# A change to a kernel

A Trainium2 kernel in Tile. Each change is traced through the code before it is run; then its result is given, and at the end why.

## The inputs

From the reference program:

~~~python
kernel_name = 'mk_adj_preln_d2_adj_256_86b661'
~~~

The reference program's inputs, by name, type and shape:

~~~text
x: float32 [3327, 256]
adj: float32 [3327, 3327]
L0_gnn_weight: float32 [256, 256]
L0_gnn_weight_u: float32 [4, 64, 1]
L0_gnn_weight_v: float32 [4, 64, 1]
L0_gnn_bias: float32 [1, 256]
L0_gnn_proj_w: float32 [256, 256]
L0_gnn_proj_b: float32 [256]
L1_gnn_W1: float32 [64, 256]
L1_gnn_W2: float32 [64, 64]
L1_gnn_W3: float32 [64, 256]
L1_gnn_U1: float32 [2, 256, 256]
L1_gnn_U2: float32 [2, 256, 256]
L1_gnn_ln_g: float32 [256]
L1_gnn_ln_b: float32 [256]
~~~

## The kernel

This version passes the check below. Parts that the changes do not touch are left out, as marked.

~~~python
from contextlib import ExitStack
import numpy as np
import concourse.bass as bass
import concourse.tile as tile
from concourse import mybir
from concourse.masks import make_identity
from concourse._compat import with_exitstack
FP = mybir.dt.float32
FR = mybir.dt.float32r
F8 = mybir.dt.float8e4
BF = mybir.dt.bfloat16
U32 = mybir.dt.uint32
# ... lines 13 to 16 left out
DRAM = bass.MemoryType.DRAM
P = 128
D = 256
DC = D // P
H = 4
O = D // H
# ... lines 23 to 25 left out
SLOPE = 0.2
# ... lines 27 to 45 left out
def kernel_body(
# ... lines 47 to 52 left out
    weight_u: bass.AP,
    weight_v: bass.AP,
    bias: bass.AP,
# ... lines 56 to 63 left out
    ln_b: bass.AP,
    out: bass.AP,
):
    nc = tc.nc
    N = x.shape[0]
# ... lines 69 to 75 stand in the diff
    small = ctx.enter_context(tc.tile_pool(name="small", bufs=3))
    dram = ctx.enter_context(tc.tile_pool(name="dram", bufs=1, space=DRAM))
    x1_d = dram.tile([N, D], FP, name="x1_d")
    z_d = dram.tile([N, D], FP, name="z_d")
    h_d = dram.tile([N, D], FP, name="h_d")
    r_d = dram.tile([N, D], FP, name="r_d")
    p_d = dram.tile([N, D], FP, name="p_d")
# ... lines 83 to 89 stand in the diff
    ident_r = const.tile([P, P], FR, name="ident_r")
    nc.vector.tensor_copy(ident_r, ident)
    mhalf = const.tile([P, 1], FP, name="mhalf")
    nc.vector.memset(mhalf, -0.5)
    one = const.tile([P, 1], FP, name="one")
    nc.vector.memset(one, 1.0)
    DX = D + 2
    wqk = const.tile([P, DC, 2 * DA], FP, name="wqk")
    def in_traced_order(begin):
        last = {}
        for ins in nc.cur_bb.bb.instructions[begin:]:
            if ins.engine not in ORDERED:
                continue
            if ins.engine in last:
                tc.add_manual_dep(
                    ins,
                    last[ins.engine].name,
# ... lines 107 to 111 left out
            last[ins.engine] = ins
    E = mybir.EngineType
    ORDERED = (E.PE, E.DVE, E.Activation, E.Pool)
    def move_rows(queue, dst, src, pn):
        for p0, p1 in ((0, pn // 16 * 16), (pn // 16 * 16, pn)):
            if p0 < p1:
                queue.dma_start(out=dst[p0:p1], in_=src[p0:p1])
    def row_of(pool, src, name, queue=nc.sync, tag=None):
        t = pool.tile([P, D], FP, tag=tag or name, name=name)
        queue.dma_start(out=t, in_=src.partition_broadcast(P))
        return t
    def mean_and_rstd(src, pn):
        st = small.tile([P, 6], FP, tag="ln_st", name="ln_st")
        nc.vector.bn_stats(st[:pn], src[:pn])
        mv = small.tile([P, 2], FP, tag="ln_mv", name="ln_mv")
        nc.vector.bn_aggr(mv[:pn], st[:pn])
# ... lines 128 to 134 left out
    def hi_and_lo(qk, p, i, s):
        pn, at = rows(i), centres[:, s : s + 1]
        if i == 0:
            nc.vector.tensor_reduce(at[DA:], p[DA:, :32], AX.X, ALU.add)
            nc.vector.tensor_scalar(at[DA:], at[DA:], -1.0 / 32, None, ALU.mult)
        nc.scalar.activation(qk[:, 0, :pn], p[:, :pn], AF.Identity, bias=at)
        yield
        nc.vector.scalar_tensor_tensor(
            qk[:, 1, :pn], p[:, :pn], at, qk[:, 0, :pn].bitcast(FP), ALU.add, ALU.subtract
        )
    def queries_and_keys(xt, i, s, ptag, keys):
        pn = rows(i)
        pq = ps.tile([P, P], FP, tag=ptag, name="pq", bufs=3)
        for c in range(DC):
            nc.tensor.matmul(
                pq[:, :pn], wqk[:, c, :], xt[:, c, :pn], start=(c == 0), stop=(c == DC - 1)
            )
        yield
        t = small.tile([P, 2, P], FR, tag="qk", name="qk", bufs=1)
# ... lines 154 to 158 left out
        if keys:
            take_keys(keys, t, i)
        yield
    def new_keys(pool):
        k_sb = pool.tile([2 * DA, N + 1], FR, tag="k_sb", name="k_sb")
# ... lines 164 to 199 stand in the diff
            )
    def take_keys(keys, qk, i):
        for v in range(2):
            nc.sync.dma_start(
# ... lines 204 to 212 stand in the diff
        if part == 1:
            nc.vector.tensor_scalar(
                k_sb[:, N:], mean[:, :1], mean[:, 1:], 1.0 / N, ALU.add, ALU.mult
            )
    EARLY = NT - 2
    def load_u(pool):
        u_sb = pool.tile([P, DC, 2, D], FP, name="u_sb")
# ... lines 220 to 226 left out
    for j, v in enumerate((ROOT, -ROOT, float(np.e), -1.0, FAR, -FAR)):
# ... lines 228 to 231 left out
    right = kept.enter_context(tc.tile_pool(name="right", bufs=1, side="right"))
    pq = right
    res = right.tile([P, NT, D], FP, tag="xa", name="res")
    xf0 = new_graph(right)
    keys = new_keys(right)
    first_traced = len(nc.cur_bb.bb.instructions)
    with ExitStack() as l0:
        p0 = l0.enter_context(tc.tile_pool(name="p0", bufs=1))
        pa = l0.enter_context(tc.tile_pool(name="pa", bufs=2))
        ps = l0.enter_context(tc.tile_pool(name="ps1", bufs=1, space=PSUM))
        def bank(k, shape):
            return ps.tile(shape, FP, tag=f"b{k}", name="pt")
        if NF < NT:
            nc.gpsimd.memset(res[:, NF, :], 0.0)
        def load_x(g0, g1):
            if g0 < min(g1, NF):
                nc.sync.dma_start(
                    out=res[:, g0 : min(g1, NF), :],
                    in_=x[g0 * P : min(g1, NF) * P, :].rearrange("(t p) d -> p t d", p=P),
                )
            if NF < g1:
                move_rows(nc.sync, res[:, NF, :], x[NF * P :, :], rows(NF))
        for i in range(4):
            load_x(i, i + 1)
        u_row = row_of(pa, weight_u, "u_row", nc.gpsimd, tag="qk")
        v_row = row_of(pa, weight_v, "v_row", nc.gpsimd, tag="qk")
        wcat = p0.tile([P, DC, 2, D], FP, tag="by", name="wcat")
        nc.scalar.dma_start(out=wcat[:, :, 0, :], in_=weight.rearrange("(c p) d -> p c d", p=P))
        nc.scalar.dma_start(out=wcat[:, :, 1, :], in_=proj_wt.rearrange("(c p) d -> p c d", p=P))
        load_x(4, 8)
        badd = row_of(p0, bias, "badd", nc.gpsimd)
        pb = row_of(pa, proj_b, "pb", nc.gpsimd, tag="xu")
        for g0 in range(8, NT, 4):
            load_x(g0, min(g0 + 4, NT))
        w1_sb = p0.tile([P, DC, DA], FP, name="w1_sb")
        nc.scalar.dma_start(out=w1_sb, in_=w1t.rearrange("(c p) a -> p c a", p=P))
        w2_sb = p0.tile([DA, DA], FP, name="w2_sb")
        nc.scalar.dma_start(out=w2_sb, in_=w2t)
        nc.scalar.dma_start(out=wqk[:, :, DA:], in_=w3t.rearrange("(c p) a -> p c a", p=P))
        sup = p0.tile([P, NT, D], FP, name="sup")
        cf = p0.tile([P, NT, H], FP, name="cf")
        eas = p0.tile([P, NT, H], FP, name="eas")
        mv = p0.tile([P, NT, 2], FP, name="mv")
# ... lines 275 to 281 stand in the diff
                st = small.tile([P, 6], FP, tag="ln_st", name="st")
                nc.vector.bn_stats(st, res[:, i, :])
                nc.vector.bn_aggr(mv[:, i, :], st)
            g, n = nc.gpsimd, slice(g0, g1)
            g.tensor_scalar(rs[:, n], mv[:, n, 1], EPS, None, ALU.add)
            g.tensor_tensor(rs[:, n], rs[:, n], mhalf.to_broadcast([P, g1 - g0]), ALU.pow)
            g.tensor_tensor(nmr[:, n], mv[:, n, 0], rs[:, n], ALU.mult)
            g.tensor_scalar(nmr[:, n], nmr[:, n], -1.0, None, ALU.mult)
        normed, turned, made = {}, {}, {}
        def normalize(i):
            normed[i] = hn = pa.tile([P, D], FP, tag="x1", name="hn")
            nc.scalar.activation(
                hn, res[:, i, :], AF.Relu, bias=nmr[:, i : i + 1], scale=rs[:, i : i + 1]
            )
        def turn(i, k):
            hn = normed.pop(i)
            pt = bank(k, [P, 512])
            for c in range(DC):
                nc.tensor.transpose(
                    pt[:, c * P : (c + 1) * P], hn[:, c * P : (c + 1) * P], ident
                )
            hT = pa.tile([P, DC, P], FP, tag="hT", name="hT")
            nc.scalar.copy(hT, pt[:, :D].rearrange("p (c n) -> p c n", c=DC))
            turned[i] = hT, pt
        def features(i, k):
            hT, pt = turned.pop(i)
            f1, f2, pw = pt[:, D : D + H], pt[:H, D + H : D + H + P], bank(k, [P, 2, D])
            for c in range(DC):
                nc.tensor.matmul(f1, hT[:, c], wuv[:, c, 0], start=(c == 0), stop=(c == DC - 1))
            for c in range(DC):
# ... lines 312 to 340 stand in the diff
                sup[:, i].rearrange("p (h o) -> p h o", h=H),
                pw[:, 0].rearrange("p (h o) -> p h o", h=H),
                eas[:, i].unsqueeze(2).to_broadcast([P, H, O]), ALU.mult,
            )
            t = pa.tile([P, D], FP, tag="xu", name="t")
            nc.vector.tensor_add(t, pw[:, 1], res[:, i])
            nc.vector.tensor_add(res[:, i], t, badd)
        class Out:
            def __init__(r, i, ot, t0):
                r.i, r.pn, r.n0, r.ot, r.t0 = i, rows(i), i * P, ot, t0
            def divide(r, k):
                r.pt = bank(k, [P, HP + 1, P])
                for v in range(HP + 1):
                    nc.tensor.transpose(
                        r.pt[: r.pn, v, :], r.ot[:, v, r.t0 : r.t0 + r.pn], ident
                    )
            def normalize(r):
                pn, i, pt = r.pn, r.i, r.pt
                rden = small.tile([P, H], FP, tag="rden", name="rden")
                nc.vector.tensor_scalar(rden[:pn], pt[:pn, HP, ::QP], 1.0 / BIG, None, ALU.max)
                nc.vector.reciprocal(rden[:pn], rden[:pn])
                x1 = pa.tile([P, D], FP, tag="x1", name="x1")
                for h in range(H):
                    hs = slice(h * O, (h + 1) * O)
                    q0 = (h % 2) * O
                    nc.vector.scalar_tensor_tensor(
# ... lines 367 to 373 stand in the diff
                nc.vector.bn_aggr(m[:pn, :2], st[:pn])
                g = nc.gpsimd
# ... lines 376 to 385 stand in the diff
                for c in range(DC):
                    nc.tensor.transpose(
                        pt[:, c, :pn], hn[:pn, c * P : (c + 1) * P], ident[:pn, :pn]
                    )
                r.hT = pa.tile([P, DC, P], FP, tag="hT", name="hT")
                nc.scalar.copy(r.hT[:, :, :pn], pt[:, :, :pn])
            def keys(r, k):
                pn = r.pn
                pq = bank(k, [P, P])
                for c in range(DC):
                    nc.tensor.matmul(
                        pq[:, :pn], wqk[:, c, :], r.hT[:, c, :pn],
                        start=(c == 0), stop=(c == DC - 1),
                    )
                r.qk = pa.tile([P, 2, P], FR, tag="qk", name="qk")
                r.split = hi_and_lo(r.qk, pq, r.i, 0)
                if r.i:
                    next(r.split)
            def take_keys(r):
                for _ in r.split:
# ... lines 406 to 411 stand in the diff
                )
            def graph(r, k):
                pn, i = r.pn, r.i
                r.pu = pu = bank(k, [P, 2, D])
                for c in range(DC):
# ... lines 417 to 429 stand in the diff
                ones_of_graph(xf0, i, i + 1)
                for v in range(2):
# ... lines 432 to 440 stand in the diff
            normalize(i)
        for c in range(DC):
            for v, row in enumerate((u_row, v_row)):
                t = pa.tile([P, D], FP, tag="x1", name="wx")
                nc.vector.tensor_mul(t, wcat[:, c, 0, :], row)
                nc.vector.tensor_reduce(
                    wuv[:, c, v], t.rearrange("p (h o) -> p h o", h=H), AX.X, ALU.add
                )
        nc.vector.tensor_add(badd, badd, pb)
        turn(0, 6)
        for i in range(AHEAD):
# ... lines 452 to 459 stand in the diff
        for c in range(DC):
            nc.tensor.transpose(pt[:DA, c, :], w1_sb[:, c, :], ident)
        nc.scalar.copy(w1n, pt[:DA])
        pt = bank(2, [P, DC, DA])
        for c in range(DC):
            nc.tensor.matmul(pt[:, c, :], w1n[:, c, :], w2_sb, start=True, stop=True)
        nc.scalar.copy(wqk[:, :, :DA], pt)
        def weigh(j, at, b, cn, *heads):
# ... lines 468 to 478 stand in the diff
            for m, acc in enumerate(accs[p]):
                mn = min(512, cn - 512 * m)
                for q in range(2):
                    h = 2 * p + q
                    nc.tensor.matmul(
                        acc[q * O : (q + 1) * O, :mn], sup[:pj, j, h * O : (h + 1) * O],
                        ws[h][:pj, 512 * m : 512 * m + mn], start=(j == 0), stop=(j == NT - 1),
                    )
        def sum_weights(accs, j):
            pj = rows(j)
            for m, acc in enumerate(accs[HP]):
                mn = min(512, cn - 512 * m)
                for h in range(H):
                    nc.tensor.matmul(
                        acc[h * QP : (h + 1) * QP, :mn],
                        eas[:pj, j, h : h + 1].to_broadcast([pj, QP]),
                        ws[h][:pj, 512 * m : 512 * m + mn], start=(j == 0), stop=(j == NT - 1),
# ... lines 496 to 513 stand in the diff
                accs = [[bank(len(half) * p + m, [P, 512]) for m in half] for p in range(HP + 1)]
            at = ats.pop((b, j))
            if step + 3 < len(order):
                load_adj(*order[step + 3])
            move_rows(
                nc.gpsimd, adj_r[j * P : j * P + rows(j), c0 : c0 + cn], at[:, :cn], rows(j)
            )
            i = j + AHEAD
            weigh(j, at, b, cn, 0, 1)
            if b == 0 and AHEAD < i <= NT:
# ... lines 524 to 526 left out
            for f in on_dve.pop(step, ()):
                f()
            weigh(j, at, b, cn, 2, 3)
            if b == 0 and i + 2 < NT:
                normalize(i + 2)
            sum_features(accs, j, 0)
            if b == 0 and i < NT:
                features(i, 7)
            for f in on_pe.pop(step, ()):
                f()
            sum_features(accs, j, 1)
            if b == 0 and i + 1 < NT:
                turn(i + 1, 6)
# ... lines 540 to 548 stand in the diff
                    nc.sync.dma_start(
                        out=ug[:, :, n, :],
# ... lines 551 to 571 stand in the diff
                        (a + (4 if last else 3), lambda r=r, kb=kb: r.keys(kb)),
                        (g, lambda r=r, kc=kc: r.graph(kc)),
# ... lines 574 to 596 stand in the diff
    def load_nodes(xa, s, g):
        for t0, t1 in ((4 * g, min(4 * g + 4, NF)), (max(4 * g, NF), min(4 * g + 4, NT))):
            if t0 < t1:
                n0, n1 = t0 * P, min(t1 * P, N)
                p = min(P, n1 - n0)
                move_rows(
                    nc.sync, xa[:, t0:t1], xa_d[s][n0:n1].rearrange("(t p) d -> p t d", p=p), p
                )
    def graph(i, s, xf, ends):
        pn, n0 = rows(i), i * P
        acc = ps.tile([P, DX], FP, tag="accr", name="accr")
        dx = D if s else DX
        for g in range(NG):
            c0 = 4 * g
            a = pw.tile([P, 4, P], FR, tag="adjt", name="adjt", bufs=ADJ)
            cn = min(4, NT - c0)
            nf = min(cn, NF - c0)
            nc.sync.dma_start(
                out=a[:, :nf, :pn].bitcast(FP),
                in_=adj_r[c0 * P : (c0 + nf) * P, n0 : n0 + pn].rearrange("(c p) n -> p c n", p=P),
            )
            if nf < cn:
                move_rows(
                    nc.sync, a[:, nf, :pn].bitcast(FP), adj_r[NF * P :, n0 : n0 + pn], rows(NF)
                )
            if g == 3:
                while ends:
                    ends.pop(0)[1]()
                ad = pw.tile([P, D], FP, tag="ad", name="ad", bufs=1)
                move_rows(nc.sync, ad, (z_d if s else p_d)[n0 : n0 + pn], pn)
            todo = [(a[: rows(c0 + j), j, :pn], c0 + j) for j in range(cn)]
            if g == 0:
# ... lines 629 to 635 stand in the diff
                yield
        def add():
            if s == 0:
                nc.vector.reciprocal(rdeg[:pn, i : i + 1], acc[:pn, D : D + 1])
            nc.vector.scalar_tensor_tensor(
                ad[:pn], acc[:pn, :D], rdeg[:pn, i : i + 1], ad[:pn], ALU.mult, ALU.add
            )
            if s == STEPS - 1:
                move_rows(nc.sync, r_d[n0 : n0 + pn], ad, pn)
        def high():
            nc.scalar.copy(hl[:pn, 0], ad[:pn])
        def low():
            nc.vector.tensor_tensor(hl[:pn, 1], ad[:pn], hl[:pn, 0].bitcast(FP), ALU.subtract)
            move_rows(nc.sync, xf_d[s + 1][n0 : n0 + pn], hl.bitcast(FP), pn)
        ends.append(("dve", add))
        if s < STEPS - 1:
            hl = pw.tile([P, 2, D], FR, tag="hl", name="hl", bufs=1)
# ... lines 653 to 655 left out
    class Rows:
        def __init__(r, i, s):
            r.i, r.s, r.pn, r.n0 = i, s, rows(i), i * P
        def queries(r):
            r.q = pq.tile([2 * DA, 2, P], FR, tag="q", name="q", bufs=3)
            for d in range(2):
                nc.sync.dma_start(
                    out=r.q[d * DA : (d + 1) * DA, :, : r.pn].bitcast(FP),
                    in_=qk_d[r.s][:, :DA, r.n0 : r.n0 + r.pn].rearrange("v a n -> a v n"),
                )
            r.pg = {}
        def logits(r, k_sb, *pieces):
            pn = r.pn
            for p in pieces:
                m0 = p * 512
                mn = min(512, N + 1 - m0)
                r.pg[p] = ps.tile([P, 512], FP, tag="lg", name="pg", bufs=3)
                for v in range(2):
                    nc.tensor.matmul(
                        r.pg[p][:pn, :mn], r.q[:, v, :pn], k_sb[:, m0 : m0 + mn],
                        start=(v == 0), stop=(v == 1),
                    )
        def evict(r, copy, *pieces):
            for p in pieces:
# ... lines 680 to 682 left out
                mn = min(512, N + 1 - m0)
                copy(r.lg[: r.pn, m0 : m0 + mn], r.pg.pop(p)[: r.pn, :mn])
        def exp(r):
            pn = r.pn
            sc = small.tile([P, 13], FP, tag="sc", name="sc", bufs=4)
            nmu, r.cx, r.cu, r.c2, r.ssum, r.tgt, *r.guesses, r.step, r.per_g = (
                sc[:, j : j + 1] for j in range(13)
            )
            nc.scalar.activation(nmu[:pn], r.lg[:pn, N:], AF.Copy, scale=-1.0)
# ... lines 692 to 694 left out
            nc.scalar.activation(
                r.e[:pn], r.lg[:pn, :N], AF.Exp, bias=nmu[:pn], accum_out=r.ssum[:pn]
            )
        def guess(r):
            pn, g = r.pn, nc.gpsimd
            l2, rs, sw, a0, m = (t[:pn] for t in r.guesses)
            ssum, tgt, step, per_g = r.ssum[:pn], r.tgt[:pn], r.step[:pn], r.per_g[:pn]
            r.ends = small.tile([P, 2, 2], FP, tag="ends", name="ends", bufs=4)
            r.at = small.tile([P, 5], FP, tag="at", name="at", bufs=4)
            at = r.at[:pn, 4:]
# ... lines 705 to 712 left out
            g.tensor_tensor(at, r.cx[:pn], a0, ALU.subtract)
            g.tensor_scalar(tgt, ssum, TOP_P, None, ALU.mult)
            g.tensor_scalar(sw, rs, ssum, FAR * DENS, ALU.mult, ALU.mult)
            g.tensor_tensor(a0, r.c2[:pn], at, ALU.subtract)
# ... lines 717 to 721 left out
            g.tensor_scalar(step, a0, m, at, ALU.mult, ALU.add)
            g.tensor_tensor(r.ends[:pn, 0, :1], tgt, sw, ALU.add)
            g.tensor_tensor(r.ends[:pn, 1, :1], tgt, sw, ALU.subtract)
            for j in (0, 2):
                g.tensor_scalar(r.at[:pn, j : j + 1], ssum, TOP_P * (1 - MARGIN), None, ALU.mult)
        def aim(r, j):
            pn = r.pn
            r.ea = small.tile([P, 1], FP, tag="ea", name="ea")
            nc.scalar.activation(r.ea[:pn], r.at[:pn, 4:], AF.Exp, bias=r.c2[:pn], scale=-1.0)
            r.aims = []
            for by in (BELOW[j],) if j < PROBES - 1 else (BELOW[j], NEAR):
                aim = small.tile([P, 1], FP, tag="aim", name="aim")
                nc.scalar.activation(
                    aim[:pn], r.ea[:pn], AF.Identity, bias=r.tgt[:pn], scale=-by / half
                )
                r.aims.append(aim)
        def probe(r):
# ... lines 739 to 741 left out
            nc.scalar.activation(
                junk[:pn], r.lg[:pn, :N], AF.Exp, bias=r.at[:pn, 4:], accum_out=r.g[:pn],
                saturate=False,
            )
        def go_on(r):
            pn = r.pn
            nc.scalar.activation(r.g[:pn], r.g[:pn], AF.Copy, scale=half)
            nc.scalar.activation(
                r.at[:pn, 4:], r.g[:pn], AF.Identity, bias=r.step[:pn], scale=r.per_g[:pn]
            )
        def narrow(r, j):
            pn = r.pn
            if j == 1:
                nc.vector.tensor_scalar(
                    r.ends[:pn, :, 1], far[:pn], r.at[:pn, 4:], None, ALU.add
                )
            nc.vector.scalar_tensor_tensor(
                r.at[:pn, 1:4:2], r.g[:pn].to_broadcast([pn, 2]), half,
# ... lines 760 to 762 left out
            nc.vector.tensor_tensor(mk[:pn], r.at[:pn, 1:3], r.at[:pn, 0:2], ALU.is_ge)
            nc.vector.copy_predicated(
                r.ends[:pn],
                mk[:pn].unsqueeze(2).to_broadcast([pn, 2, 2]),
                r.at[:pn, 3:].unsqueeze(1).to_broadcast([pn, 2, 2]),
# ... lines 768 to 779 left out
            nc.vector.tensor_tensor(r.at[:pn, 4:], w, nhi, ALU.add)
        def threshold(r):
            r.th = small.tile([P, 1], FP, tag="th", name="th")
            nc.scalar.activation(
                r.th[: r.pn], r.at[: r.pn, 4:], AF.Exp, bias=r.cu[: r.pn], scale=-1.0
# ... lines 785 to 819 left out
        def make_sure(r):
            pn, g = r.pn, nc.gpsimd
            sums, top = r.found
            ok, gone, last = sure[:pn, r.s * NT + r.i], r.vm[:pn, :1], r.vm[:pn, 1:]
            g.tensor_tensor(ok[:, 1:2], r.tgt[:pn], sums[:pn, :1], ALU.subtract)
            g.tensor_tensor(ok[:, 2:], last, top[:pn], ALU.subtract)
# ... lines 826 to 854 left out
        def product(r, xa, *groups):
            for g in groups:
                if g == 0:
                    r.acc = ps.tile([P, D], FP, tag="acca", name="acca", bufs=1)
# ... lines 859 to 864 left out
        def load_sum(r):
# ... lines 866 to 868 left out
            r.x1 = pw.tile([P, D], FP, tag="y_or_x1", name="x1", bufs=1)
            move_rows(nc.sync, r.x1, x1_d[r.n0 : r.n0 + pn], pn)
        def scale(r):
# ... lines 872 to 917 left out
    def general_cut(i, s, k_sb, pows):
        r = Rows(i, s)
        pn = r.pn
# ... lines 921 to 924 left out
        for p in range(NP):
            r.logits(k_sb, p)
            m0 = p * 512
            mn = min(512, N - m0)
# ... lines 929 to 957 left out
        above, lim, ties, kept = col("above"), col("lim"), col("ties"), col("kept")
# ... lines 959 to 978 left out
    assert NP == 7 and NG == 7
# ... lines 980 to 982 left out
    PLANS = (
        (
# ... lines 985 to 988 left out
            graph b.low a.probe c.transpose.1 graph m.evict.v.6 c.transpose.4
            c.copy_transposed.s.4 d.small_products c.product.2 m.evict.v.5 m.exp a.narrow.1
            m2.logits.0 graph c.transpose.2 c.product.0 a.aim.2 c.product.6 graph graph
            b.largest m2.logits.1 c.scale c.copy_transposed.v.2 a.probe d.store_features
            m2.evict.s.0 b.last_kept m2.logits.2 c.transpose.6 c.transpose.3 graph a.narrow.2
# ... lines 994 to 996 left out
            graph c.transpose.5
# ... lines 998 to 1006 left out
            b.largest graph m2.logits.0 graph c.product.5 graph m.evict.s.6 a.aim.2 a.probe
            c.copy_transposed.s.6 c.product.6 graph m2.logits.1 m.exp a.narrow.2 b.last_kept
            m2.evict.v.0 c.scale c.features_t m2.logits.2 a.aim.3 m2.evict.s.1 graph b.make_sure
            graph c.copy_features_t c.query a.probe graph m.guess b.keep a.narrow.3
            """,
            """
            graph a.narrow.2 m3.queries b.threshold graph ends.dve c.transpose.0 a.probe graph
            a.narrow.1 m2.logits.1 c.copy_transposed.s.0 c.transpose.1 b.low graph ends.dve
# ... lines 1015 to 1019 left out
            c.copy_transposed.s.5 c.product.5 graph m.logits.6 b.last_kept m.evict.s.6
            c.copy_transposed.s.6 a.aim.2 c.product.6 a.probe b.keep graph c.scale m.evict.v.5
            a.go_on c.features_t c.copy_features_t m2.logits.0 a.probe m.evict.s.3 c.query
            d.store_features d.store_sum a.aim.3 b.make_sure graph m.logits.3
            """,
        ),
        (
            """
            c.copy_transposed.v.4 c.copy_transposed.s.0 a.probe m.logits.3 c.copy_transposed.s.3
            ends.dve m.evict.v.2 c.scale b.threshold c.load_sum m.evict.s.3 a.go_on
            c.transpose.3 m.logits.4 ends.act m.logits.5 b.low a.aim.1 a.probe c.product.6 graph
            m.logits.6 graph m.evict.s.4 graph graph a.narrow.1 m.evict.v.6 m2.logits.0
            m.evict.s.5 a.aim.2 ends.dve c.transpose.0 graph m2.logits.1 c.copy_transposed.s.1
            c.transpose.1 m3.queries c.product.1 c.transpose.6 graph c.copy_transposed.s.6
            b.largest c.store_output a.probe c.copy_transposed.v.5 m.exp b.last_kept m.guess
            a.narrow.2 b.keep a.aim.3 a.probe c.product.2 b.make_sure graph m2.logits.2
# ... lines 1036 to 1043 left out
            c.transpose.4 graph a.probe c.copy_transposed.s.3 m.evict.v.4 c.copy_transposed.v.4
            m2.logits.0 c.transpose.5 ends.dve c.transpose.6 m.exp graph c.load_sum c.product.2
            a.narrow.1 c.product.3 m2.logits.1 a.aim.2 a.probe b.largest m.guess graph
            b.last_kept c.copy_transposed.s.5 c.copy_transposed.v.6 m2.logits.2 a.narrow.2
            m2.evict.s.0 b.keep c.product.4 graph c.product.5 c.product.6 c.scale c.norm
            m2.evict.s.1 a.aim.3 graph graph a.probe a.narrow.3 graph c.store_output b.make_sure
            """,
            """
            m.evict.v.3 graph a.aim.1 b.threshold m.guess a.narrow.2 m3.queries graph
            c.transpose.0 m.logits.6 m.evict.v.6 b.low b.largest ends.dve c.transpose.1
            m.logits.4 graph c.copy_transposed.s.0 c.product.0 m.evict.s.4 c.copy_transposed.s.1
            c.transpose.2 graph c.transpose.3 c.copy_transposed.s.2 ends.act b.last_kept a.probe
            a.narrow.1 m.evict.v.5 c.copy_transposed.s.3 c.load_sum m2.logits.1 m.exp
            m2.evict.s.0 m.evict.v.2 a.narrow.3 c.product.1 c.transpose.4 c.copy_transposed.s.4
            c.transpose.5 c.product.2 c.transpose.6 m2.logits.2 a.go_on graph m.logits.3 graph
            c.product.3 c.copy_transposed.s.5 c.product.4 m2.logits.0 b.make_sure a.probe graph
            m2.evict.s.1 a.aim.2 c.product.5 b.keep c.copy_transposed.s.6 a.aim.3 c.product.6
            a.probe ends.dve c.scale a.probe c.norm c.store_output m.logits.5
# ... lines 1062 to 1074 left out
    with ExitStack() as fast:
        ps = fast.enter_context(tc.tile_pool(name="ps2", bufs=2, space=PSUM))
        px = fast.enter_context(tc.tile_pool(name="px", bufs=1))
        u_sb = load_u(px)
        pw = fast.enter_context(tc.tile_pool(name="pw", bufs=2))
        tiles = {}
# ... lines 1081 to 1085 left out
        def parts_of_graph(s, xf):
            for i in range(NT):
                yield from graph(i, s, xf, graph_ends)
        graphs, filled = parts_of_graph(0, xf0), False
        due = 0.0
        xa = res
        def filler(share):
            nonlocal due, filled
            due += share
            while due >= 1.0 - 1e-6:
                due -= 1.0
                filled = next(graphs, "all") == "all"
        def end_graph(engine):
            while graph_ends and graph_ends[0][0] == engine:
                graph_ends.pop(0)[1]()
        copies = {"v": nc.vector.tensor_copy, "s": nc.scalar.copy}
        def do(r, what, args):
            f = getattr(r, what, None)
            if what in ("logits",):
                f(keys[0], *map(int, args))
            elif what in ("evict", "copy_transposed"):
                f(copies[args[0]], *map(int, args[1:]))
# ... lines 1108 to 1113 left out
            elif what == "query":
                f(next_keys if r.i >= EARLY else None)
            elif what in ("high", "low_part"):
                next(r.qk)
            else:
                f(*map(int, args))
        for s in range(STEPS):
            end = s == STEPS - 1
            plans = [[t.split(".") for t in p.split()] for p in PLANS[s]]
            for n in range(-3, NT + 3):
                plan = plans[0 if n < 2 else 1 if n < NT else 2]
                fills = sum(t == ["graph"] for t in plan)
# ... lines 1126 to 1132 stand in the diff
                    while not filled:
                        filler(1.0)
                    while graph_ends:
                        end_graph(graph_ends[0][0])
                    graphs, filled = parts_of_graph(s + 1, load_graph(right, s + 1)), False
                    next_keys = new_keys(right)
                if n == NT + 1 and not end:
                    load_keys(next_keys, s + 1, 0)
                if n == NT + 2 and not end:
                    new_tile(s + 1, 0)
                group = 0
                for role, *what in plan:
                    if role == "graph":
# ... lines 1146 to 1152 stand in the diff
                        end_graph(what[0])
                    elif 0 <= n - ROLES[role] < NT:
                        i = n - ROLES[role]
                        if what[0] == "queries":
# ... lines 1157 to 1161 left out
            if not end:
                keys = next_keys
                new_tile(s + 1, 1)
        filler(1.0)
        assert filled and not graph_ends
        in_traced_order(first_traced)
    kept.close()
    with ExitStack() as gen:
        ps = gen.enter_context(tc.tile_pool(name="ps3", bufs=2, space=PSUM))
# ... lines 1171 to 1182 left out
        with tc.If(lost_v > 0):
            for s in range(STEPS):
                with ExitStack() as st:
                    pc = st.enter_context(tc.tile_pool(name=f"gc{s}", bufs=1))
                    pw = st.enter_context(tc.tile_pool(name=f"gw{s}", bufs=1))
                    pq = pw
                    pows = pc.tile([P, MANT], FP, name="pows")
                    for m in range(MANT):
                        nc.vector.memset(pows[:, m : m + 1], 2.0 ** -(m + 1))
# ... lines 1192 to 1198 stand in the diff
                        load_nodes(xa, s, g)
                    for i in range(NT):
                        r = general_cut(i, s, keys[0], pows)
                        ends = []
                        for _ in graph(i, s, xf, ends):
# ... lines 1204 to 1206 left out
                        for g in range(NG):
                            r.transpose(g)
                            r.copy_transposed(nc.scalar.copy, g)
                            r.product(xa, g)
                        if s == STEPS - 1:
                            r.load_sum()
                            r.scale()
                            r.norm()
                            r.store_output()
                        else:
                            r.scale()
# ... lines 1218 to 1220 left out
                            for _ in r.qk:
# ... lines 1222 to 1226 left out
def kernel(**inputs):
# ... lines 1228 to 1233 left out
    laid = {
# ... lines 1235 to 1238 left out
        "weight_u": a["L0_gnn_weight_u"].reshape(-1),
        "weight_v": a["L0_gnn_weight_v"].reshape(-1),
        "bias": a["L0_gnn_bias"].reshape(-1),
# ... lines 1242 to 1257 left out
    for i, (shape, dtype) in enumerate(_OUTS):
# ... lines 1259 to 1265 left out
~~~

## The check

Each version is built for the chip and then run in the instruction-level simulator with its race detector on. The run must end, and the outputs must be finite and agree with the reference within bounds. A version can fail by a data race, a semaphore race, a deadlock, NaN or inf, wrong values, a read of memory that it has not written, or a refusal by the build. The simulator fills memory that was never written with NaN and refuses most reads of bytes that still belong to an earlier tile. Tile gives a tile its slot at its first write; tiles of one tag take their slots in the order in which the code first writes them, while other ready work may be reordered; a deadlock over slots is found when the kernel is built. The race detector takes semaphore waits and drains, with what follows from them, as order. Queue order serves between TensorE's matmuls and transposes, except in the row-tile case below; on another engine it does not order a compute instruction's write after an earlier compute instruction's read, whatever the distance. It also counts as data races, when nothing orders them, two engines on one PSUM bank and 32-partition quadrant, reads included; two matmuls from different row tiles of one tiling mode into one bank and quadrant; and two Pool instructions in which different Q7 cores both read or both write the same 16 partitions, the cores being counted from each operand's start partition. A wait on an engine's compute instruction covers its earlier compute instructions. Most reads of SBUF or PSUM bytes last written under another tensor's name are refused, padding included.

## Change 1, to the kernel above

~~~diff
--- before.py
+++ after.py
@@ -69,7 +69,13 @@
     NT = (N + P - 1) // P
     NF = N // P
     NG = (NT + 3) // 4
-    HB = 8
+    BLOCKS = ((0, 6), (6, 14), (14, 22), (22, NT))
+    SPREADS = ((0, 4), (4, 6), (6, 10), (10, 14), (14, 18), (18, 22), (22, NT))
+    WIDE = max(t1 - t0 for t0, t1 in BLOCKS)
+    assert N == 3327 and NT == 26
+    def block_of(c):
+        b = next(b for b, (t0, t1) in enumerate(BLOCKS) if t0 <= c < t1)
+        return b, c - BLOCKS[b][0]
     def rows(i):
         return min(P, N - i * P)
     const = ctx.enter_context(tc.tile_pool(name="const", bufs=1))
@@ -83,7 +89,7 @@
     xf_d = [dram.tile([N, 2, D], FP, name=f"xf{s}_d") for s in range(STEPS)]
     xa_d = [h_d, dram.tile([N, D], FP, name="xa_d")]
     qk_d = [dram.tile([2, 2 * DA, N], FP, name=f"qk{s}_d") for s in range(STEPS)]
-    f2_d = dram.tile([H, N], FP, name="f2_d")
+    f2_d = dram.tile([H, NT * P], FP, name="f2_d")
     adj_r = dram.tile([N, N], FP, name="adj_r")
     ident = const.tile([P, P], FP, name="ident")
     make_identity(nc, ident)
@@ -164,36 +170,37 @@
         return k_sb, small.tile([2 * DA, 2], FP, tag="mean", name="mean")
     def new_graph(pool):
         return [
-            pool.tile([P, min(HB, NT - c), 2 * DX - 2], FR, tag=f"xf{c}", name=f"xf{c}")
-            for c in range(0, NT, HB)
+            pool.tile([P, t1 - t0, 2 * DX - 2], FR, tag=f"xf{t0}", name=f"xf{t0}")
+            for t0, t1 in BLOCKS
         ]
     def ones_of_graph(xf, c0, c1):
-        b = c0 // HB
+        b, c = block_of(c0)
         nc.gpsimd.tensor_copy(
-            xf[b][:, c0 - b * HB : c1 - b * HB, D:DX],
+            xf[b][:, c : c + c1 - c0, D:DX],
             one.unsqueeze(2).to_broadcast([P, c1 - c0, DX - D]),
         )
     def load_graph(pool, s):
         xf = new_graph(pool)
-        for g in range(0, NT, 4):
-            b = g // HB
+        for g0, g1 in SPREADS:
             if s == 0:
-                ones_of_graph(xf, g, min(g + 4, NT))
-            for t0, t1 in ((g, min(g + 4, NF)), (max(g, NF), min(g + 4, NT))):
+                ones_of_graph(xf, g0, g1)
+            for t0, t1 in ((g0, min(g1, NF)), (max(g0, NF), g1)):
                 if t0 < t1:
+                    b, c = block_of(t0)
                     n0, n1 = t0 * P, min(t1 * P, N)
                     p = min(P, n1 - n0)
                     for v in range(2):
                         move_rows(
                             nc.gpsimd,
-                            xf[b][:, t0 - b * HB : t1 - b * HB, v * DX : v * DX + D].bitcast(FP),
+                            xf[b][:, c : c + t1 - t0, v * DX : v * DX + D].bitcast(FP),
                             xf_d[s][n0:n1, v].rearrange("(t p) d -> p t d", p=p), p,
                         )
         return xf
-    def part_of_keys(part):
-        return ((0, EARLY * P), (EARLY * P, N))[part]
+    def part_of_keys(s, part):
+        n = (EARLY if s else BLOCKS[-1][0] - 2) * P
+        return ((0, n), (n, N))[part]
     def load_keys(keys, s, part):
-        n0, n1 = part_of_keys(part)
+        n0, n1 = part_of_keys(s, part)
         for v in range(2):
             nc.sync.dma_start(
                 out=keys[0][v * DA : (v + 1) * DA, n0:n1].bitcast(FP), in_=qk_d[s][v, DA:, n0:n1]
@@ -204,9 +211,9 @@
                 out=keys[0][v * DA : (v + 1) * DA, i * P : i * P + rows(i)].bitcast(FP),
                 in_=qk[DA:, v, : rows(i)].bitcast(FP),
             )
-    def mean_of_keys(keys, part):
+    def mean_of_keys(keys, s, part):
         k_sb, mean = keys
-        n0, n1 = part_of_keys(part)
+        n0, n1 = part_of_keys(s, part)
         nc.vector.tensor_reduce(
             mean[:, part : part + 1], k_sb[:, n0:n1].bitcast(FP), AX.X, ALU.add
         )
@@ -275,7 +282,6 @@
         rs = p0.tile([P, NT], FP, name="rs")
         nmr = p0.tile([P, NT], FP, name="nmr")
         wuv = p0.tile([P, DC, 2, H], FP, name="wuv")
-        cb_end = p0.tile([P, H, N - (NT - 1) // HB * HB * P], FP, name="cb_end")
         def stats(g0):
             g1 = min(g0 + 2, NT)
             for i in range(g0, g1):
@@ -312,29 +318,26 @@
                 nc.tensor.matmul(f2, wuv[:, c, 1], hT[:, c], start=(c == 0), stop=(c == DC - 1))
             for c in range(DC):
                 nc.tensor.matmul(pw, hT[:, c], wcat[:, c], start=(c == 0), stop=(c == DC - 1))
-            if i % 4 == 0:
+            t0, t1 = next(s for s in SPREADS if s[0] <= i < s[1])
+            if i == t0:
                 made["ef"] = pa.tile([H, 4, P], FP, tag="ef", name="ef", bufs=1)
             nc.scalar.activation(eas[:, i], f1, AF.Exp, scale=SLOPE)
             nc.scalar.activation(cf[:, i], f1, AF.Exp, scale=1.0 - SLOPE)
-            nc.scalar.activation(made["ef"][:, i % 4], f2, AF.Exp, scale=SLOPE - 1.0)
-            if i % 4 == 3 or i == NT - 1:
-                spread(i // 4 * 4, i + 1, made["ef"])
+            nc.scalar.activation(made["ef"][:, i - t0], f2, AF.Exp, scale=SLOPE - 1.0)
+            if i == t1 - 1:
+                spread(t0, t1, made["ef"])
             made[i] = pw
         def spread(t0, t1, ef):
-            n0, n1 = t0 * P, min(t1 * P, N)
+            n0, n1 = t0 * P, t1 * P
             nc.sync.dma_start(
                 out=f2_d[:, n0:n1], in_=ef.rearrange("h t n -> h (t n)")[:, : n1 - n0]
             )
-            b = t0 // HB
+            b, c = block_of(t0)
             for h in range(H):
-                src = f2_d[h, n0:n1]
-                if b == (NT - 1) // HB:
-                    nc.sync.dma_start(out=cb_end[:, h], in_=src.partition_broadcast(P))
-                else:
-                    nc.sync.dma_start(
-                        out=xf0[b][:, t0 - b * HB : t1 - b * HB, h * P : (h + 1) * P].bitcast(FP),
-                        in_=src.partition_broadcast(P).rearrange("q (t n) -> q t n", n=P),
-                    )
+                nc.sync.dma_start(
+                    out=xf0[b][:, c : c + t1 - t0, h * P : (h + 1) * P].bitcast(FP),
+                    in_=f2_d[h, n0:n1].partition_broadcast(P).rearrange("q (t n) -> q t n", n=P),
+                )
         def take(i):
             pw = made.pop(i)
             nc.vector.tensor_tensor(
@@ -367,7 +370,7 @@
                         x1[:pn, hs], pt[:pn, h // 2, q0 : q0 + O], rden[:pn, h : h + 1],
                         res[:pn, i, hs], ALU.mult, ALU.add,
                     )
-                move_rows(nc.sync, x1_d[r.n0 : r.n0 + pn], x1, pn)
+                r.x1 = x1
                 st = small.tile([P, 6], FP, tag="ln_st", name="ln_st")
                 nc.vector.bn_stats(st[:pn], x1[:pn])
                 m = small.tile([P, 4], FP, tag="ln_m", name="ln_m")
@@ -376,10 +379,20 @@
                 g.tensor_scalar(m[:pn, 2:3], m[:pn, 1:2], EPS, None, ALU.add)
                 g.tensor_tensor(m[:pn, 2:3], m[:pn, 2:3], mhalf[:pn], ALU.pow)
                 g.tensor_scalar(m[:pn, 3:], m[:pn, :1], -1.0, m[:pn, 2:3], ALU.mult, ALU.mult)
+                r.m = m
+            def relu(r):
+                pn, i, m = r.pn, r.i, r.m
                 nc.scalar.activation(
-                    res[:pn, i], x1[:pn], AF.Relu, bias=m[:pn, 3:], scale=m[:pn, 2:3]
-                )
-                move_rows(nc.sync, h_d[r.n0 : r.n0 + pn], res[:, i], pn)
+                    res[:pn, i], r.x1[:pn], AF.Relu, bias=m[:pn, 3:], scale=m[:pn, 2:3]
+                )
+            def store(r):
+                pn, n0 = r.pn, r.n0
+                move_rows(nc.sync, x1_d[n0 : n0 + pn], r.x1, pn)
+                move_rows(nc.sync, h_d[n0 : n0 + pn], res[:, r.i], pn)
+            def output(r):
+                r.normalize()
+                r.relu()
+                r.store()
             def turn(r, k):
                 pn, hn = r.pn, res[:, r.i]
                 pt = bank(k, [P, DC, P])
@@ -406,6 +419,8 @@
                     pass
                 pn, n0 = r.pn, r.n0
                 take_keys(keys, r.qk, r.i)
+            def store_keys(r):
+                pn, n0 = r.pn, r.n0
                 nc.sync.dma_start(
                     out=qk_d[0][:, :, n0 : n0 + pn].rearrange("v a n -> a v n"),
                     in_=r.qk[:, :, :pn].bitcast(FP),
@@ -417,13 +432,15 @@
                     nc.tensor.matmul(
                         pu[:pn], r.hT[:, c, :pn], ug[:, c], start=(c == 0), stop=(c == DC - 1)
                     )
-                nc.scalar.copy(xf0[i // HB][:pn, i % HB, :D], pu[:pn, 0])
+                b, c = block_of(i)
+                nc.scalar.copy(xf0[b][:pn, c, :D], pu[:pn, 0])
                 xu = pa.tile([P, D], FP, tag="xu", name="xu")
                 nc.scalar.copy(xu[:pn], pu[:pn, 1])
                 move_rows(nc.sync, p_d[r.n0 : r.n0 + pn], xu, pn)
             def take_graph(r):
                 pn, n0, i = r.pn, r.n0, r.i
-                xc = xf0[i // HB][:, i % HB]
+                b, c = block_of(i)
+                xc = xf0[b][:, c]
                 nc.vector.tensor_tensor(
                     xc[:pn, DX:], r.pu[:pn, 0], xc[:pn, :D].bitcast(FP), ALU.subtract
                 )
@@ -432,9 +449,9 @@
                     move_rows(
                         nc.sync, xf_d[0][n0 : n0 + pn, v], xc[:, v * DX : v * DX + D].bitcast(FP), pn
                     )
-        CH = HB * P
+        CH = WIDE * P
         HP = H // 2
-        AHEAD = 10
+        AHEAD = 8
         for i in (0, 2):
             stats(i)
         for i in (0, 1):
@@ -452,8 +469,8 @@
             if i % 2 == 0:
                 stats(i + 4)
             normalize(i + 2)
-            turn(i + 1, (6, 0)[(i + 1) % 2])
-            features(i, (7, 1)[i % 2])
+            turn(i + 1, (6, 4)[(i + 1) % 2])
+            features(i, (7, 5)[i % 2])
             take(i)
         w1n = p0.tile([DA, DC, P], FP, name="w1n")
         pt = bank(2, [P, DC, P])
@@ -468,11 +485,9 @@
             pj = rows(j)
             for h in heads:
                 ws[h] = w = pa.tile([P, CH], FP, tag="w", name="w", bufs=7)
-                if cn == CH:
-                    cb = xf0[b][:pj, :, h * P : (h + 1) * P].bitcast(FP)
-                    a, o = (t[:pj].rearrange("p (t n) -> p t n", n=P) for t in (at, w))
-                else:
-                    cb, a, o = cb_end[:pj, h], at[:pj, :cn], w[:pj, :cn]
+                cw = -(-cn // P) * P
+                cb = xf0[b][:pj, :, h * P : (h + 1) * P].bitcast(FP)
+                a, o = (t[:pj, :cw].rearrange("p (t n) -> p t n", n=P) for t in (at, w))
                 nc.vector.scalar_tensor_tensor(o, cb, cf[:pj, j, h : h + 1], a, ALU.max, ALU.mult)
         def sum_features(accs, j, p):
             pj = rows(j)
@@ -496,18 +511,20 @@
                     )
         ats = {}
         def load_adj(b, j):
-            c0, pj = b * CH, rows(j)
-            cn = min(CH, N - c0)
+            c0, pj = BLOCKS[b][0] * P, rows(j)
+            cn = min(BLOCKS[b][1] * P, N) - c0
             ats[b, j] = at = pa.tile([P, CH], FP, tag="at", name="at", bufs=4)
+            if cn % P:
+                nc.gpsimd.memset(at[:, cn : -(-cn // P) * P], 0.0)
             move_rows(nc.sync, at[:, :cn], adj_t[j * P : j * P + pj, c0 : c0 + cn], pj)
-        NB = (N + CH - 1) // CH
+        NB = len(BLOCKS)
         order = [(b, j) for b in range(NB) for j in range(NT)]
         for b, j in order[:3]:
             load_adj(b, j)
         on_pe, on_dve = {}, {}
         for step, (b, j) in enumerate(order):
-            c0 = b * CH
-            cn = min(CH, N - c0)
+            c0 = BLOCKS[b][0] * P
+            cn = min(BLOCKS[b][1] * P, N) - c0
             if j == 0:
                 ws = {}
                 half = range((cn + 511) // 512)
@@ -540,9 +557,6 @@
             sum_weights(accs, j)
             if j < NT - 1:
                 continue
-            for k in sorted(on_pe):
-                for f in on_pe.pop(k):
-                    f()
             if b == 0:
                 ug = p0.tile([P, DC, 2, D], FP, tag="by", name="ug")
                 for n in range(STEPS):
@@ -551,21 +565,17 @@
                         in_=u1t[STEPS - 1 - n].rearrange("(c p) j -> p c j", p=P),
                     )
             ot = pa.tile([P, HP + 1, CH], FP, tag="ot", name="ot", bufs=1)
-            copies = (nc.scalar.copy, nc.vector.tensor_copy)
             for p in range(HP + 1):
                 for m, acc in enumerate(accs[p]):
                     mn = min(512, cn - 512 * m)
-                    copies[(p + m) % 2](ot[:, p, 512 * m : 512 * m + mn], acc[:, :mn])
-            for k in sorted(on_dve):
-                for f in on_dve.pop(k):
-                    f()
+                    nc.scalar.copy(ot[:, p, 512 * m : 512 * m + mn], acc[:, :mn])
             outs = [Out(c0 // P + t, ot, t * P) for t in range((cn + P - 1) // P)]
             if b < NB - 1:
                 last = b == NB - 2
                 for k, r in enumerate(outs):
-                    a = step + 1 + 3 * k
+                    a = step + 1 + (1 + 13 * k // 5 if last else 1 + 3 * k)
                     ka, kb, kc = ((3, 4)[k % 2], (5, 6)[k % 2], 7) if last else (6, 7, 6)
-                    g = a + 5
+                    g = a + (5 if last or k < WIDE - 1 else 4)
                     for when, f in (
                         (a, lambda r=r, ka=ka: r.divide(ka)),
                         (a + (3 if last else 2), lambda r=r, kb=kb: r.turn(kb)),
@@ -574,23 +584,36 @@
                     ):
                         on_pe.setdefault(when, []).append(f)
                     for when, f in (
-                        (a + 1, r.normalize),
-                        (a + (5 if last else 4), r.take_keys),
+                        (a + 1, r.output),
+                        (a + (5 if last else 4), lambda r=r: (r.take_keys(), r.store_keys())),
                         (g + 1, r.take_graph),
                     ):
                         on_dve.setdefault(when, []).append(f)
+        assert not on_pe
+        for k in sorted(on_dve):
+            for f in on_dve.pop(k):
+                f()
+        mean_of_keys(keys, 0, 0)
+        n = len(outs)
+        free = [3, 4, 5, 6, 7, 0, 1, 2]
         for k, r in enumerate(outs):
-            r.divide(k)
-            r.normalize()
-        mean_of_keys(keys, 0)
+            r.divide(free[k])
+        for k in range(n + 2):
+            if k < n:
+                outs[k].normalize()
+            if 0 <= k - 2:
+                outs[k - 2].keys(free[k - 2])
+            if k < n:
+                outs[k].relu()
+            if 0 <= k - 2:
+                outs[k - 2].take_keys()
+            if 0 <= k - 1 < n:
+                outs[k - 1].turn(free[n + k - 1])
         for k, r in enumerate(outs):
-            r.turn(2 + k)
-        for k, r in enumerate(outs):
-            r.keys(4 + k)
-            r.take_keys()
-        for k, r in enumerate(outs):
-            r.graph(k)
+            r.graph(free[n + k])
             r.take_graph()
+            r.store_keys()
+            r.store()
     pl = ctx.enter_context(tc.tile_pool(name="pl", bufs=1))
     lng = row_of(pl, ln_g, "lng")
     lnb = row_of(pl, ln_b, "lnb")
@@ -629,7 +652,8 @@
                 todo.insert(0, (ident_r[:pn, :pn], i))
             for n, (w, c) in enumerate(todo):
                 begin, end = g == 0 and n == 0, g == NG - 1 and n == len(todo) - 1
-                xc = xf[c // HB][: rows(c), c % HB]
+                b, at = block_of(c)
+                xc = xf[b][: rows(c), at]
                 nc.tensor.matmul(acc[:pn, :dx], w, xc[:, :dx], start=begin, stop=False)
                 nc.tensor.matmul(acc[:pn, :D], w, xc[:, DX:], start=False, stop=end)
             if g < NG - 1:
@@ -1126,7 +1150,7 @@
                 if s and n == -3:
                     continue
                 if n == -1:
-                    mean_of_keys(keys, 1)
+                    mean_of_keys(keys, s, 1)
                     if s:
                         xa = right.tile([P, NT, D], FP, tag="xa", name="xa")
                 if n == NT and not end:
@@ -1146,7 +1170,7 @@
                         if s and n == 0 and group < NG:
                             load_nodes(xa, s, group)
                         if n == NT + 1 and not end and group == 1:
-                            mean_of_keys(next_keys, 0)
+                            mean_of_keys(next_keys, s + 1, 0)
                         group += 1
                         filler(parts(s, n) / fills)
                     elif role == "ends":
@@ -1192,7 +1216,7 @@
                     keys, u_sb = new_keys(pc), load_u(pc)
                     for part in (0, 1):
                         load_keys(keys, s, part)
-                        mean_of_keys(keys, part)
+                        mean_of_keys(keys, s, part)
                     xf = load_graph(pc, s)
                     xa = pc.tile([P, NT, D], FP, name="xa")
                     for g in range(NG):
~~~

### Trace

1. Diff inventory, in order.
- Sizes: `HB = 8` gives way to `BLOCKS` (6, 8, 8 and 4 tiles), `SPREADS`, `WIDE = 8` and `block_of`. `f2_d` widens to NT*P = 3328.
- Graph tiles: tags become xf0, xf6, xf14, xf22. `ones_of_graph` and `load_graph` are re-indexed.
- Keys: `part_of_keys(s, part)` splits at 20*128 when s = 0.
- `cb_end` is removed. `features` and `spread` use `SPREADS`, and every factor goes into `xf0`.
- `Out`: `normalize` is split into `normalize`, `relu`, `store` and `output`; `take_keys` is split into `take_keys` and `store_keys`.
- `CH = WIDE * P`, `AHEAD` 10 to 8, warm-up banks (6,4)/(7,5).
- `weigh` reads `cw` columns; `load_adj` adds a Pool memset; the mid-loop flushes are removed; ACT alone copies `ot`; the step table changes.
- Tail: four outs, banks from `free`, a software pipeline over k, then a final graph/store loop.
- `mean_of_keys` call sites gain s.

2. Shapes. N = 3327, NT = 26, NF = 25, rows(25) = 127. The xf tiles hold 6+8+8+4 = 26 rows of 514 floats, as many as before. `cb_end` (4*255*4 = 4080 bytes) goes away. Space does not grow here.

3. Does any spread straddle a block or overrun `ef`? The SPREADS edges include 6, 14 and 22, and the largest width is 4, which `ef` [H, 4, P] holds. The last one stores 512 columns up to 3328, inside `f2_d`. Row 127 of tile 25 comes from `nc.gpsimd.memset(res[:, NF, :], 0.0)`, so its factor is computed from written data.

4. Are factors ready in time? Warm-up runs features 0..7, so spreads (0,4) and (4,6) precede step 0. In block 0, `i = j + AHEAD` reaches 25 at j = 17, so blocks 1 to 3 are filled before step 26.

5. `weigh` in block 3: cn = 3327-2816 = 511, cw = 512. Column 511 of `at` is written by `nc.gpsimd.memset(at[:, cn : -(-cn // P) * P], 0.0)`, and 0..510 by the DMA. Matmuls read mn = 511 columns. In block 0, cw = 768 against a 6-tile xf. All three views agree in shape. The memset is SBUF on Pool, which is legal.

6. Slots of `at` (bufs=4): step s loads s+3, whose slot belonged to s-1. All readers of s-1 are traced earlier, so the new memset closes no cycle.

7. PSUM banks. Block 0 has cn 768, two halves, accumulators 0..5. Blocks 1 and 2 also use 0..5, and block 3 has one half, 0..2. Side work uses 6 and 7, and in block 3 uses 3..7. Warm-up ends with turn(8, 6), so banks 4 and 5 are finished by then in trace order.

8. Step table. Block 0's outs: a = 27+3k, k = 5 gives 42. Block 1's: a = 53+3k, k = 7 gives a = 74, keys 77, graph g = 78 on bank 6, take_graph 79. Bank 6 is free of block 3's accumulators. Block 2's: a = 79+13k//5, k = 7 gives 97, g = 102, take_graph 103. Steps run to 103, so `assert not on_pe` holds.

9. Do two `hT` slots suffice in the steady part? For block 1's outs, turn is at a+2 and graph at a+5 at the latest; turn(k+2) is at a+8. For block 2's, graph is at a+5 and turn(k+2) no earlier than a+8. Each graph precedes the reuse.

10. Tail: block 3 covers tiles 22..25, so n = 4 where the old last block, tiles 24 and 25, had 2. Banks: divide 3,4,5,6; turn 7,0,1,2; keys 3,4,5,6; graph 7,0,1,2. The indices stay below 8.

11. x1 in the tail: `pa` has bufs=2 and `x1` has no override, yet `outs[k].store()` comes at the end, so x1 of k = 2 needs the slot of k = 0. Does this block? The remaining reader is a `nc.sync` DMA, ready once x1[0] is written. `ORDERED = (E.PE, E.DVE, E.Activation, E.Pool)` omits sync, so that DMA can go ahead of its trace position and release the slot. The `qk` tag is similar: its late reader is the sync DMA in `store_keys`. Neither forms a necessary cycle.

12. hT in the tail: `r.hT = pa.tile([P, DC, P], FP, tag="hT", name="hT")`, again two slots. Readers are `keys` and, in `graph`, the matmuls with `r.hT[:, c, :pn]`. By hand:
- k=1: turn(0) writes hT0.
- k=2: keys(0) reads hT0; turn(1) writes hT1.
- k=3: keys(1); turn(2) must write hT2 by `nc.scalar.copy(r.hT[:, :, :pn], pt[:, :, :pn])`.
- k=4: keys(2), turn(3). k=5: keys(3).
- Only then the final loop, graph(0)..graph(3).
hT2's slot is hT0's, which stays live until graph(0)'s matmuls. Two more tiles are requested than can be live.

13. Can graph(0) move ahead, as the stores can? It is TensorE work. `in_traced_order(first_traced)` ties each PE instruction to the one before it, and `first_traced` is taken before the `l0` block, so the tail is covered. graph(0) comes after keys(2) and keys(3). keys(2) reads hT2, hT2's copy needs the slot, and the slot needs graph(0). The cycle is closed: hT2 copy → graph(0) → keys(2) → hT2 copy. Lines 107 to 111 are left out, but the printed call and `last[ins.engine] = ins` show the chain. The old tail with two outs held exactly two hT tiles and escaped this.

14. Remaining places. `m` (small, bufs=3) is consumed by `relu` in the same k trip. Key means: part 0 ends at 20*128, so it covers keys delivered before the tail, and part 1 is read at n = -1. `graph` via `block_of(c)` indexes within each tile. Nothing here fails sooner at build.

15. Weighing: the x1 and qk overcommitments can drain through sync DMAs. The hT one cannot, because its releasing reader is pinned on TensorE behind a consumer of the blocked tile. It holds on every schedule and should surface as a slot deadlock when the kernel is built, before any simulated value or race.

Verdict before the run: it deadlocks (chance of passing: 4 in 100).

### Result

The version deadlocked.

~~~text
DeadlockException: Deadlock detected!
Tile q_5115 (needed by I-5116, InstDMACopy from kernel.py::686) is waiting for a slot of tag 'q' (without tag= or offset=, a tile's tag is its name) of pool 'right' (bufs=3); all of that tag's slots are held by q_4829, q_4844, q_4932.
Tile hT_4723 (needed by I-4724, InstTensorCopy from kernel.py::404) is waiting for a slot of tag 'hT' (without tag= or offset=, a tile's tag is its name) of pool 'pa' (bufs=2); all of that tag's slots are held by hT_4665, hT_4694.
If the tiles on a line above must be live at the same time, raise bufs= for their tag or give some of them another tag.
  line 1285, in kernel: with _tile.TileContext(nc) as tc:
~~~

## Trying a fix

Steps 12 and 13 found this: hT_4723 is the tail's third tile, hT_4665 and hT_4694 the two awaiting `graph`. Four must live together, so both printed `hT` tiles get bufs=4. The q_5115 line is likely downstream: later TensorE readers are chained behind the block.

~~~diff
--- before.py
+++ after.py
@@ -307,5 +307,5 @@
                     pt[:, c * P : (c + 1) * P], hn[:, c * P : (c + 1) * P], ident
                 )
-            hT = pa.tile([P, DC, P], FP, tag="hT", name="hT")
+            hT = pa.tile([P, DC, P], FP, tag="hT", name="hT", bufs=4)
             nc.scalar.copy(hT, pt[:, :D].rearrange("p (c n) -> p c n", c=DC))
             turned[i] = hT, pt
@@ -401,5 +401,5 @@
                         pt[:, c, :pn], hn[:pn, c * P : (c + 1) * P], ident[:pn, :pn]
                     )
-                r.hT = pa.tile([P, DC, P], FP, tag="hT", name="hT")
+                r.hT = pa.tile([P, DC, P], FP, tag="hT", name="hT", bufs=4)
                 nc.scalar.copy(r.hT[:, :, :pn], pt[:, :, :pn])
             def keys(r, k):
~~~

All four tail `turn` copies get a slot without waiting for a tail `graph`. Two more slots of 1024 bytes per partition fit within the 4080 bytes that `cb_end` released. The x1 and qk slots are freed by sync DMAs. The remaining risk is a hidden second fault in the new tail or its banks, a race that only the simulator can show; a pass is more likely than not. Chance of passing: 77 in 100.

The patched version passed the check.

The pass confirms that four `hT` slots end the deadlock and that no second fault, race included, shows in the check; the patched version was not run on a chip. The patch cures the fault: each tail tile has its own slot and the new tail order stays. It gives up 2048 bytes per partition. Moving `graph(k)` ahead of `turn(k+2)` in the tail loop is another place to mend, untested.

## Why change 1 failed

When the last reader of a tile is ordered behind the write or a reader of a later tile of the same tag, the slots of the tag must cover these two and every tile between them that is still live when the later one is written. In the tail, `graph(0)` to `graph(3)` are all ordered behind `keys(3)`, so the slots must cover all four hT tiles. The rule follows from slots given at the first write and from `in_traced_order(first_traced)`, which covers the tail. Before the change the last block had two tiles, 24 and 25, hence two hT tiles for two slots.

On a chip. The build stops while the instructions are being ordered, so no program exists and nothing reaches a chip.

The trace in hindsight. The forecast of a deadlock was right. Step 13 decided it, on the hand run of step 12. Step 13 leaned on the partly left-out body of `in_traced_order`; both results agree with its reading. Step 11's doubts about x1 and qk are settled by the patched version, which passes with the slots of both tags unchanged. Step 7 is wrong that the warm-up ends with `turn(8, 6)` and that banks 4 and 5 are finished by then: `features(7, 5)` and `take(7)` are traced after it and still use those banks. They are traced before the first accumulators, so the verdict does not change. The trace did not foresee the message's q line; that line went away with the patch to `hT` alone, which bears out that it was a consequence.

To carry over. When a tail loop is software-pipelined or its block grows, find the last reader of each tile and the latest tile of the same tag whose write or reader it is ordered behind. `bufs` must cover these two and the tiles between them that are still live when the later one is written. A tile that is only allocated earlier in the code, and that nothing ahead of that reader needs, can wait for its slot.
